# A change to a kernel

A Trainium2 kernel in Tile for eight cores. Each change is traced through the code before it is run; then its result is given, and at the end why.

## The inputs

From the reference program:

~~~python
kernel_name = 'mk_perceiver_d1_seqx_r4_887c45'
~~~

The reference program's inputs, by name, type and shape, before any split over the cores:

~~~text
x: bfloat16 [16, 64, 1024]
ctx_1024: bfloat16 [16, 1601, 256]
mask_SxS2_ff0: bfloat16 [64, 1601]
L0_attn_w_gate: bfloat16 [2752, 1024]
L0_attn_w_up: bfloat16 [2752, 1024]
L0_attn_w_down: bfloat16 [1024, 2752]
L0_ffn_router_w: bfloat16 [8, 1024]
L0_ffn_router_b: bfloat16 [8]
L0_ffn_A: bfloat16 [8, 16, 1024]
L0_ffn_Bm: bfloat16 [8, 1024, 16]
~~~

## The kernel

This version passes the check below.

~~~python
import contextlib
import math
from concourse import mybir
import concourse.bass as bass
from concourse.masks import make_identity
from concourse.libnrt import PhysicalAddress, get_dma_mask_from_physical, logical_to_physical_core_id
A = mybir.AluOpType
F = mybir.ActivationFunctionType
X = mybir.AxisListType.X
BF = mybir.dt.bfloat16
FP = mybir.dt.float32
ALL = [list(range(8))]
T = 1601
NC = 13
TP = NC * 128
I = 2752
NB = 22
KZ = 1376
CH = [(c * 512, min(512, I - c * 512)) for c in range(6)]
EPS = 1e-5
FORCE = False
def input_shard_spec():
    eight = ("core_a", "core_b", "hbm")
    return {
        "x": (eight, None, None),
        "ctx_1024": (eight, None, None),
        "L0_attn_w_gate": (None, eight),
        "L0_attn_w_up": (None, eight),
        "L0_attn_w_down": (eight, None),
    }
def kernel(tc, ins, outs):
    nc = tc.nc
    x_d = ins["x"].rearrange("b s d -> (b s) d")
    ctx_d = ins["ctx_1024"]
    mask_d = ins["mask_SxS2_ff0"][:, :]
    V, S_, G, P = nc.vector, nc.scalar, nc.gpsimd, nc.tensor
    outer = contextlib.ExitStack()
    order = contextlib.ExitStack()
    order.enter_context(tc.manual_schedule(engines={P.engine, S_.engine, V.engine}))
    keep = outer.enter_context(tc.sbuf_pool(name="keep", bufs=1))
    pmisc = outer.enter_context(tc.psum_pool(name="pmisc", bufs=2))
    wreg = outer.enter_context(tc.sbuf_pool(name="wreg", bufs=1))
    ident = keep.tile([128, 128], BF, name="ident")
    negh = keep.tile([128, 1], FP, name="negh")
    ones = keep.tile([128, 1], FP, name="ones")
    x_sb = keep.tile([128, 1024], BF, name="x_sb")
    x1 = keep.tile([128, 1024], FP, name="x1")
    wg = keep.tile([128, 8, I], BF, name="wg")
    t_wd = keep.tile([128, NB, 128], BF, name="t_wd")
    art = keep.tile([128, 8, 136], BF, name="art")
    bmt = keep.tile([128, 128, 8], BF, name="bmt")
    rb = keep.tile([1, 8], BF, name="rb")
    onesb = keep.tile([1, 128], BF, name="onesb")
    rall = keep.tile([128, 32], FP, name="rall")
    res = keep.tile([128, 2, 512], BF, name="res")
    bad = keep.tile([128, 4], FP, name="bad")
    badi = keep.tile([1, 1], mybir.dt.int32, name="badi")
    io = keep.tile([128, 8], FP, name="io")
    dum = keep.tile([128, 1], FP, name="dum")
    warm = keep.tile([128, 128], BF, name="warm")
    xn = keep.tile([128, 1024], BF, name="xn")
    xt = keep.tile([128, 8, 128], BF, name="xt")
    nb = keep.tile([128, 1], FP, name="nb")
    def half():
        return pmisc.tile([128, 1024], BF, name="half", tag="misc")
    def keep_warm(out, n):
        for _ in range(n):
            P.transpose(out[:, 0:128], warm[:], warm[:])
    def stats_done(pool, st, scale, tag):
        mv = pool.tile([128, 2], FP, name="mv" + tag)
        V.bn_aggr(mv[:], st[:])
        ve = pool.tile([128, 1], FP, name="ve" + tag)
        k = 1.0 / (scale * scale)
        V.tensor_scalar(ve[:], mv[:, 1:2], k, EPS * k, op0=A.mult, op1=A.add)
        rs = pool.tile([128, 1], FP, name="rs" + tag)
        G.tensor_tensor(rs[:], ve[:], negh[:], A.pow)
        return mv[:, 0:1], rs[:]
    def q_stats(pool, tag):
        st = pool.tile([128, 2, 6], FP, name="st" + tag)
        for h in range(2):
            V.bn_stats(st[:, h, :], x_sb[:, h * 512:(h + 1) * 512])
        return stats_done(pool, st, 1.0 / math.sqrt(32.0), tag)
    def q_cols(q, mr, c0, c1):
        V.tensor_scalar(q[:, c0:c1], x_sb[:, c0:c1], mr[0], mr[1], op0=A.subtract, op1=A.mult)
    def m_zero(m):
        for par in range(2):
            for b in range(2):
                r0 = par * 64 + b * 32
                V.memset(m[r0:r0 + 32, par::2, (1 - b) * 256:(2 - b) * 256], 0.0)
    def m_ident(m, groups, copy):
        for g in groups:
            o0 = (1 - g % 2) * 64
            copy(m[o0:o0 + 64, g, :].rearrange("p (k s) -> p k s", k=8),
                 ident[o0:o0 + 64, o0:o0 + 64].unsqueeze(1).to_broadcast([64, 8, 64]))
    def m_part(m, mi, q, qp, g, engs):
        par = g % 2
        for b in range(2):
            r0 = par * 64 + b * 32
            for r in range(4):
                h = g * 4 + r
                P.transpose(qp[r0:r0 + 32, r * 64:(r + 1) * 64], q[b * 64:(b + 1) * 64, h * 32:(h + 1) * 32],
                            ident[b * 64:(b + 1) * 64, b * 64:(b + 1) * 64])
        for b in range(2):
            r0 = par * 64 + b * 32
            engs[b](m[r0:r0 + 32, mi, b * 256:(b + 1) * 256], qp[r0:r0 + 32, 0:256])
    def keys(s, si, c2, kp, c0, c1, evac):
        for c in range(c0, c1):
            kk = 128 if c < 12 else 65
            P.transpose(kp[:, (c - c0) * 128:(c - c0) * 128 + kk], c2[0:kk, c].rearrange("p g b d -> p (g b d)"), ident[0:kk, 0:kk])
        n1 = min(T, c1 * 128)
        for par in range(2):
            lo = par * 64
            evac[par](s[lo:lo + 64, 2 * si + par, c0 * 128:n1], kp[lo:lo + 64, 0:n1 - c0 * 128])
    vv = (V.tensor_copy, V.tensor_copy)
    vs = (V.tensor_copy, S_.copy)
    with contextlib.ExitStack() as es:
        att = es.enter_context(tc.sbuf_pool(name="att", bufs=1))
        twp = es.enter_context(tc.sbuf_pool(name="twp", bufs=2))
        ppool = es.enter_context(tc.sbuf_pool(name="pp", bufs=4))
        psc = es.enter_context(tc.psum_pool(name="psc", bufs=2))
        pav = es.enter_context(tc.psum_pool(name="pav", bufs=2))
        s_t = att.tile([128, 8, TP], BF, name="s_t")
        v_t = att.tile([128, NC, 8, 2, 33], BF, name="v_t")
        m_t = att.tile([128, 8, 512], BF, name="m_t")
        q = att.tile([128, 1024], BF, name="q")
        st1 = att.tile([128, 8, 6], FP, name="st1")
        c_t = wreg.tile([128, NC, 2, 256], BF, name="c_t", offset=0)
        c2s = [wreg.tile([128, NC, 2, 2, 32], BF, name="c2_%d" % k, offset=13312 + 3328 * k) for k in range(2)]
        c2s += [wreg.tile([128, NC, 2, 2, 32], BF, name="c2_%d" % k, offset=31232 + 3328 * (k - 2)) for k in range(2, 4)]
        wn_g = wreg.tile([128, NB, 128], BF, name="wn_g", offset=19968)
        wn_u = wreg.tile([128, NB, 128], BF, name="wn_u", offset=25600)
        wn_d = att.tile([128, I], BF, name="wn_d")
        an = att.tile([128, 1024], BF, name="an")
        bn = att.tile([128, 8, 8, 16], BF, name="bn")
        bn2 = att.tile([128, 8, 8, 16], BF, name="bn2")
        rn = att.tile([8, 1024], BF, name="rn")
        nc.sync.dma_start(out=x_sb[:, 0:512], in_=x_d[:, 0:512])
        nc.scalar.dma_start(out=x_sb[:, 512:1024], in_=x_d[:, 512:1024])
        V.memset(dum[:], 0.0)
        S_.activation(dum[:], dum[:], F.Exp)
        V.memset(warm[:], 0.0)
        keep_warm(half(), 36)
        G.memset(ident[:], 0.0)
        G.memset(s_t[:, :, T:TP], 0.0)
        def load_c(c0, c1):
            for b in range(2):
                nc.sync.dma_start(out=c_t[:, c0:c1, b, :],
                                  in_=ctx_d[b, c0 * 128:c1 * 128, :].rearrange("(c p) d -> p c d", p=128))
        load_c(0, 4)
        nc.sync.dma_start(out=s_t[64:128, 0, 0:T], in_=mask_d)
        load_c(4, 8)
        load_c(8, 12)
        nc.sync.dma_start(out=c_t[0:65, 12, :, :], in_=ctx_d[:, 1536:T, :].rearrange("b p d -> p b d"))
        nc.sync.dma_start(out=s_t[0:64, 1, 0:T], in_=mask_d)
        for w, name in ((wn_g, "L0_attn_w_gate"), (wn_u, "L0_attn_w_up")):
            nc.sync.dma_start(out=w[:, 0:21, :], in_=ins[name][0:2688, :].rearrange("(p j) h -> p j h", p=128))
            nc.sync.dma_start(out=w[0:64, 21, :], in_=ins[name][2688:I, :])
        nc.sync.dma_start(out=wn_d[:], in_=ins["L0_attn_w_down"][:, :])
        nc.sync.dma_start(out=an[:], in_=ins["L0_ffn_A"].rearrange("e r d -> (e r) d"))
        nc.sync.dma_start(out=rn[:], in_=ins["L0_ffn_router_w"][:, :])
        nc.sync.dma_start(out=bn[:].rearrange("p e c r -> p e (c r)"),
                          in_=ins["L0_ffn_Bm"].rearrange("e (p c) r -> p e (c r)", p=128))
        for g in range(2, 8):
            lo = (1 - g % 2) * 64
            nc.sync.dma_start(out=s_t[lo:lo + 64, g, 0:T], in_=mask_d)
        nc.sync.dma_start(out=rb[:], in_=ins["L0_ffn_router_b"][:].unsqueeze(0))
        make_identity(nc, ident[:], nomemset=True)
        G.memset(negh[:], -0.5)
        G.memset(ones[:], 1.0)
        G.memset(onesb[:], 1.0)
        G.iota(io[:], pattern=[[1, 8]], base=0, channel_multiplier=0, allow_small_or_imprecise_dtypes=True)
        G.memset(v_t[:, :, :, :, 32:33], 1.0)
        G.memset(t_wd[64:128, NB - 1, :], 0.0)
        m_zero(m_t)
        def values(g, c0, c1, copy):
            if c0 < 12:
                copy(v_t[:, c0:min(c1, 12), g, :, 0:32], c_t[:, c0:min(c1, 12), :, g * 32:(g + 1) * 32])
            if c1 == NC:
                copy(v_t[0:65, 12, g, :, 0:32], c_t[0:65, 12, :, g * 32:(g + 1) * 32])
        def regroup(pr, c0, c1, copy):
            c2 = c2s[pr]
            for b in range(2):
                src = c_t[:, :, b, pr * 64:(pr + 1) * 64].rearrange("p c (g d) -> p c g d", g=2)
                if c0 < 12:
                    copy(c2[:, c0:min(c1, 12), :, b, :], src[:, c0:min(c1, 12)])
                if c1 == NC:
                    copy(c2[0:65, 12, :, b, :], src[0:65, 12])
        def job_keys(pr, c0, c1):
            kp = half()
            keys(s_t, pr, c2s[pr], kp, c0, c1, vv)
        def job_m(g, engs=vv):
            qp = half()
            m_part(m_t, g, q, qp, g, engs)
        mr = q_stats(att, "1")
        m_ident(m_t, (0,), S_.copy)
        regroup(0, 0, 4, V.tensor_copy)
        q_cols(q, mr, 0, 128)
        kp = psc.tile([128, 2048], BF, name="kp", tag="sp")
        for c in range(4):
            P.transpose(kp[:, c * 128:(c + 1) * 128], c2s[0][:, c].rearrange("p g b d -> p (g b d)"), ident[:])
        V.tensor_copy(s_t[0:64, 0, 0:512], kp[0:64, 0:512])
        m_part(m_t, 0, q, half(), 0, vv)
        V.tensor_copy(s_t[64:128, 1, 0:512], kp[64:128, 0:512])
        gg = G.tensor_copy
        for c0, c1 in ((0, 4), (4, 8), (8, NC)):
            values(0, c0, c1, gg)
        m_ident(m_t, (1,), gg)
        regroup(1, 0, NC, gg)
        values(1, 0, NC, gg)
        m_ident(m_t, (2, 3), gg)
        values(2, 0, NC, gg)
        regroup(2, 0, NC, gg)
        values(3, 0, NC, gg)
        m_ident(m_t, (4, 5), gg)
        values(4, 0, NC, gg)
        regroup(3, 0, NC, gg)
        values(5, 0, NC, gg)
        m_ident(m_t, (6, 7), gg)
        values(6, 0, NC, gg)
        values(7, 0, NC, gg)
        gg(bn2[:], bn[:].rearrange("p e c r -> p c e r"))
        jobs = []
        def prep_gu(w, tw):
            for j0 in range(0, NB, 4):
                def job(j0=j0):
                    wp = half()
                    n = 0
                    for j in range(j0, min(j0 + 4, NB)):
                        kk = 128 if j < 21 else 64
                        P.transpose(wp[:, n:n + kk], w[0:kk, j, :], ident[0:kk, 0:kk])
                        n += kk
                    V.tensor_copy(tw[:, j0 * 128:j0 * 128 + n], wp[:, 0:n])
                jobs.append(job)
        def prep_d(w):
            for j0 in range(0, NB, 4):
                def job(j0=j0):
                    wp = half()
                    for n, j in enumerate(range(j0, min(j0 + 4, NB))):
                        src = w[:, j:2688:21] if j < 21 else w[:, 2688:I]
                        P.transpose(wp[0:(128 if j < 21 else 64), n * 128:(n + 1) * 128], src, ident[:])
                    j1 = min(j0 + 4, 21)
                    V.tensor_copy(t_wd[:, j0:j1, :], wp[:, 0:(j1 - j0) * 128].rearrange("p (j h) -> p j h", h=128))
                    if j0 + 4 > 21:
                        V.tensor_copy(t_wd[0:64, 21, :], wp[0:64, (21 - j0) * 128:(22 - j0) * 128])
                jobs.append(job)
        def gather(dst, src):
            with tc.collective(replica_groups=ALL, shared_outs=[dst[:]], sems=1) as cc:
                inc = cc.remote_dma_broadcast_einops(dst[:], src, remote_sem=cc.sems[0], repeat="R p f -> S p R f")
                cc.wait_inc(cc.sems[0], inc, acquire=[dst[:]])
        def expert_weights():
            ap, bp, rp = half(), half(), pav.tile([128, 1024], BF, name="rp", tag="av")
            for h in range(8):
                P.transpose(ap[:, h * 128:(h + 1) * 128], an[:, h * 128:(h + 1) * 128], ident[:])
            for c in range(8):
                P.transpose(bp[:, c * 128:(c + 1) * 128], bn2[:, c].rearrange("p e r -> p (e r)"), ident[:])
            for h in range(8):
                P.transpose(rp[:, h * 8:(h + 1) * 8], rn[:, h * 128:(h + 1) * 128], ident[0:8, 0:8])
            S_.copy(art[:, :, 0:128], ap[:].rearrange("p (h e) -> p h e", h=8))
            S_.copy(bmt[:], bp[:].rearrange("q (c p) -> q p c", c=8))
            S_.copy(art[:, :, 128:136], rp[:, 0:64].rearrange("p (h e) -> p h e", h=8))
            S_.activation(dum[:], dum[:], F.Silu)
            keep_warm(pav.tile([128, 1024], BF, name="wp", tag="av"), 28)
        tw_g = twp.tile([128, I], BF, name="tw_g", tag="tw")
        tw_u = twp.tile([128, I], BF, name="tw_u", tag="tw")
        wus = []
        def gather_u():
            wus.append(wreg.tile([128, 8, I], BF, name="wu", offset=0))
            gather(wus[0], tw_u[:])
        def pair_jobs(pr):
            jobs.append(lambda: job_m(2 * pr))
            jobs.append(lambda: job_m(2 * pr + 1))
            for c0, c1 in ((0, 4), (4, 8), (8, 11), (11, NC)):
                jobs.append(lambda c0=c0, c1=c1: job_keys(pr, c0, c1))
        def job_piece(c0, c1):
            regroup(0, c0, c1, V.tensor_copy)
            job_keys(0, c0, c1)
        def job_first():
            q_cols(q, mr, 128, 512)
            job_m(1)
            q_cols(q, mr, 512, 1024)
        jobs.append(lambda: job_piece(4, 8))
        jobs.append(lambda: job_piece(8, 12))
        jobs.append(lambda: job_piece(12, NC))
        jobs.append(job_first)
        pair_jobs(1)
        prep_gu(wn_g, tw_g)
        pair_jobs(2)
        jobs.insert(len(jobs) - 6, lambda: gather(wg, tw_g[:]))
        prep_gu(wn_u, tw_u)
        pair_jobs(3)
        jobs.append(gather_u)
        prep_d(wn_d)
        units = [(g, c) for g in range(8) for c in range(NC)]
        avs = {}
        def scores(u):
            sp = psc.tile([128, 2, 512], FP, name="sp", tag="sp")
            for k in range(2):
                g, c = units[u + k]
                P.matmul(sp[:, k, :], s_t[:, g, c * 128:(c + 1) * 128], m_t[:, g, :], start=True, stop=True)
            pt = ppool.tile([128, 2, 512], BF, name="pt")
            S_.activation(pt[:], sp[:], F.Exp)
            return pt
        def finish(g):
            av = avs.pop(g)
            rec = rall[:, g * 4:(g + 1) * 4]
            tmp = twp.tile([128, 4, 32], FP, name="tmp")
            V.reciprocal(rec, av[:, :, 32])
            for b in range(2):
                for k in range(2):
                    lo = k * 64
                    V.tensor_tensor(tmp[b * 64:b * 64 + 64].rearrange("p (a k) d -> p a k d", k=2)[:, :, k, :],
                                    av[lo:lo + 64, 2 * b:2 * b + 2, 0:32],
                                    rec[lo:lo + 64, 2 * b:2 * b + 2].unsqueeze(2).to_broadcast([64, 2, 32]), A.mult)
            V.tensor_tensor(x1[:, g * 128:(g + 1) * 128], tmp[:].rearrange("p r d -> p (r d)"),
                            x_sb[:, g * 128:(g + 1) * 128], A.add)
            V.bn_stats(st1[:, g, :], x1[:, g * 128:(g + 1) * 128])
        def apply_v(u, pt, k):
            g, c = units[u + k]
            if c == 0:
                avs[g] = pav.tile([128, 4, 33], FP, name="av", tag="av")
            kk = 128 if c < 12 else 65
            for i in range(4):
                P.matmul(avs[g][:, i, :], pt[0:kk, k, i * 128:(i + 1) * 128], v_t[0:kk, c, g, i // 2, :],
                         start=(c == 0 and i == 0), stop=(c == NC - 1 and i == 3))
            if c == NC - 1:
                finish(g)
            return c == NC - 1
        pend = []
        for u in range(0, len(units), 2):
            pt = scores(u)
            pend += [(u, pt, 0), (u, pt, 1)]
            last = False
            while len(pend) > 4:
                last = apply_v(*pend.pop(0)) or last
            if jobs and u > 0 and not last:
                jobs.pop(0)()
        while pend:
            apply_v(*pend.pop(0))
        assert not jobs
        expert_weights()
        wu = wus[0]
        mean2, rs2 = stats_done(keep, st1, 1.0, "2")
    wdp = outer.enter_context(tc.sbuf_pool(name="wdp", bufs=1))
    wd = wdp.tile([128, 8, NB * 128], BF, name="wd")
    gather(wd, t_wd[:].rearrange("p j h -> p (j h)"))
    def dense(mean, rs, exact, hook=None):
        es = contextlib.ExitStack()
        t = "e" if exact else "f"
        ffn = es.enter_context(tc.sbuf_pool(name="ffn" + t, bufs=1))
        pmm = es.enter_context(tc.psum_pool(name="pmm" + t, bufs=4))
        ptr = es.enter_context(tc.psum_pool(name="ptr" + t, bufs=2))
        def norm_t(src, mean, rs, second):
            if second is not V:
                V.scalar_tensor_tensor(nb[:], mean, -1.0, rs, op0=A.mult, op1=A.mult)
            V.tensor_scalar(xn[:, 0:512], src[:, 0:512], mean, rs, op0=A.subtract, op1=A.mult)
            if second is V:
                V.tensor_scalar(xn[:, 512:1024], src[:, 512:1024], mean, rs, op0=A.subtract, op1=A.mult)
            else:
                S_.activation(xn[:, 512:1024], src[:, 512:1024], F.Identity, bias=nb[:], scale=rs)
            for k, eng in ((0, V.tensor_copy), (1, V.tensor_copy if second is V else S_.copy)):
                tp = ptr.tile([128, 1024], BF, name="tp", tag="tp")
                for h in range(4):
                    P.transpose(tp[:, h * 128:(h + 1) * 128], xn[:, (4 * k + h) * 128:(4 * k + h + 1) * 128], ident[:])
                eng(xt[:, 4 * k:4 * k + 4, :], tp[:, 0:512].rearrange("p (h n) -> p h n", h=4))
        norm_t(x1, mean, rs, V)
        s = ffn.tile([128, I], BF, name="s")
        sT = ffn.tile([128, NB, 128], BF, name="sT")
        ab = ffn.tile([128, I], BF, name="ab")
        u_ = ffn.tile([128, I], BF, name="u_")
        junk = ffn.tile([128, I], BF, name="junk")
        acc = ffn.tile([128, 6], FP, name="acc")
        unit = ffn.tile([128, 1], FP, name="unit")
        mid = ffn.tile([128, 17], FP, name="mid")
        cnt = ffn.tile([128, 24], FP, name="cnt")
        dd = ffn.tile([128, 24], FP, name="dd")
        stp = ffn.tile([128, 16], FP, name="stp")
        lim = ffn.tile([128, 12], FP, name="lim")
        def count(n, at, col, start=0.0):
            V.tensor_scalar(junk[:, 0:n], ab[:, 0:n], at, start, op0=A.is_le, op1=A.add, accum_out=cnt[:, col:col + 1])
            return cnt[:, col:col + 1]
        def bisect(steps, n, k):
            for i, w in enumerate(steps):
                V.tensor_scalar(dd[:, i:i + 1], count(n, mid[:, i:i + 1], i), float(k), -0.5, op0=A.is_lt, op1=A.add)
                V.scalar_tensor_tensor(mid[:, i + 1:i + 2], dd[:, i:i + 1], stp[:, i:i + 1], mid[:, i:i + 1],
                                       op0=A.mult, op1=A.add)
            return mid[:, len(steps):len(steps) + 1]
        def search_start(n, start, steps):
            V.reduce_sum(unit[:], acc[:, 0:(n + 511) // 512], axis=X)
            V.tensor_scalar(unit[:], unit[:], 1.0 / n, None, op0=A.mult)
            V.tensor_scalar(mid[:, 0:1], unit[:], start, None, op0=A.mult)
            for i, w in enumerate(steps):
                G.tensor_scalar(stp[:, i:i + 1], unit[:], 2.0 * w, None, op0=A.mult)
        def secant(t, n, k):
            lo, hi, slope, inv = (lim[:, i:i + 1] for i in range(4, 8))
            V.scalar_tensor_tensor(lo, unit[:], -0.1, t, op0=A.mult, op1=A.add)
            V.scalar_tensor_tensor(hi, unit[:], 0.1, t, op0=A.mult, op1=A.add)
            cl = count(n, lo, 16)
            ch = count(n, hi, 17)
            V.tensor_scalar(dd[:, 17:18], cl, -1.0, float(k), op0=A.mult, op1=A.add)
            V.tensor_tensor(dd[:, 16:17], ch, cl, A.subtract)
            V.tensor_scalar(dd[:, 16:17], dd[:, 16:17], 1.0, 5.0, op0=A.max, op1=A.mult)
            V.reciprocal(inv, dd[:, 16:17])
            V.tensor_tensor(slope, inv, unit[:], A.mult)
            V.scalar_tensor_tensor(lim[:, 8:9], dd[:, 17:18], slope, lo, op0=A.mult, op1=A.add)
            V.tensor_scalar(inv, slope, -float(n) / I, None, op0=A.mult)
            return lim[:, 8:9], inv
        def newton(t, inv, i, damp):
            slope = inv
            if damp != 1.0:
                slope = lim[:, i - 8:i - 7]
                G.tensor_scalar(slope, inv, damp, None, op0=A.mult)
            V.scalar_tensor_tensor(lim[:, i:i + 1], count(I, t, i, -float(KZ)), slope, t, op0=A.mult, op1=A.add)
            return lim[:, i:i + 1]
        def project(w, c0, n):
            ps = pmm.tile([128, 512], FP, name="ps")
            for h in range(8):
                P.matmul(ps[:, 0:n], xt[:, h, :], w[:, h, c0:c0 + n], start=(h == 0), stop=(h == 7))
            return ps
        for k, (c0, n) in enumerate(CH):
            ps = project(wg, c0, n)
            S_.activation(s[:, c0:c0 + n], ps[:, 0:n], F.Silu)
            S_.activation(ab[:, c0:c0 + n], s[:, c0:c0 + n], F.Abs, accum_out=acc[:, k:k + 1])
            if not exact and k == 0:
                search_start(512, 0.8, (0.4, 0.2, 0.1))
                th = bisect((0.4, 0.2, 0.1), 512, 256)
            if not exact and k == 2:
                th, inv = secant(th, 1536, 768)
        if exact:
            search_start(I, 1.0, [0.5 ** k for k in range(1, 17)])
            th = bisect([0.5 ** k for k in range(1, 17)], I, KZ)
        else:
            for i, damp in ((9, 1.0), (10, 0.7), (11, 0.5)):
                th = newton(th, inv, i, damp)
        dps = []
        def down(q, j0):
            if j0 == 0:
                dps.append(pmm.tile([128, 512], FP, name="ps"))
            a, b = ((0, 4), (4, 6), (6, 8))[q]
            for j in range(j0, min(j0 + 4, NB)):
                kk = 128 if j < 21 else 64
                P.matmul(dps[q][:, 0:(b - a) * 128].rearrange("p (r h) -> p r h", r=b - a), sT[0:kk, j, :],
                         wd[0:kk, a:b, j * 128:(j + 1) * 128], start=(j == 0), stop=(j == NB - 1))
        def blocks(k):
            j0 = 4 * k
            tp = ptr.tile([128, 1024], BF, name="tp", tag="tp")
            j1 = min(j0 + 4, 21)
            for n, j in enumerate(range(j0, min(j0 + 4, NB))):
                kk = 128 if j < 21 else 64
                P.transpose(tp[0:kk, n * 128:(n + 1) * 128], u_[:, j * 128:j * 128 + kk], ident[:])
            S_.copy(sT[:, j0:j1, :], tp[:, 0:(j1 - j0) * 128].rearrange("p (j n) -> p j n", n=128))
            if j0 + 4 > 21:
                S_.copy(sT[0:64, 21, :], tp[0:64, (21 - j0) * 128:(22 - j0) * 128])
        def up(k):
            c0, n = CH[k]
            ps = project(wu, c0, n)
            if k < 3:
                S_.copy(u_[:, c0:c0 + n], ps[:, 0:n])
                G.tensor_tensor(u_[:, c0:c0 + n], u_[:, c0:c0 + n], s[:, c0:c0 + n], A.mult)
            return ps
        def select(k, ps):
            c0, n = CH[k]
            if k < 3:
                V.scalar_tensor_tensor(u_[:, c0:c0 + n], ab[:, c0:c0 + n], th, u_[:, c0:c0 + n], op0=A.is_gt, op1=A.mult)
            else:
                V.tensor_tensor(u_[:, c0:c0 + n], ps[:, 0:n], s[:, c0:c0 + n], A.mult)
        def mask(k):
            c0, n = CH[k]
            V.scalar_tensor_tensor(s[:, c0:c0 + n], ab[:, c0:c0 + n], th, s[:, c0:c0 + n], op0=A.is_gt, op1=A.mult)
        pss = [up(k) for k in range(4)]
        if hook:
            hook()
        select(0, None)
        mask(3)
        select(3, pss[3])
        select(1, None)
        blocks(0)
        pss.append(up(4))
        blocks(3)
        blocks(1)
        mask(4)
        mask(5)
        select(4, pss[4])
        select(2, None)
        pss.append(up(5))
        select(5, pss[5])
        blocks(2)
        down(0, 0)
        blocks(4)
        down(0, 4)
        blocks(5)
        for j0 in (8, 12, 16, 20):
            down(0, j0)
        st2 = ffn.tile([128, 4, 6], FP, name="st2")
        def residual(q):
            a, b = ((0, 512), (512, 768), (768, 1024))[q]
            V.tensor_tensor(x1[:, a:b], dps[q][:, 0:b - a], x1[:, a:b], A.add)
            for c in range(a, b, 256):
                V.bn_stats(st2[:, c // 256, :], x1[:, c:c + 256])
        if not exact:
            V.tensor_scalar(lim[:, 0:1], unit[:], 2.0 ** -7, None, op0=A.mult)
            V.scalar_tensor_tensor(lim[:, 2:3], th, 2.0 ** -6, lim[:, 0:1], op0=A.mult, op1=A.max)
            V.tensor_tensor(lim[:, 0:1], th, lim[:, 2:3], A.subtract)
            V.tensor_tensor(lim[:, 1:2], th, lim[:, 2:3], A.add)
            below, above = count(I, lim[:, 0:1], 18), count(I, lim[:, 1:2], 19)
            V.tensor_scalar(bad[:, 2:3], below, float(KZ), None, op0=A.is_lt)
            V.tensor_scalar(bad[:, 3:4], above, float(KZ), None, op0=A.is_ge)
            jk = ffn.tile([128, 32], FP, name="jk")
            V.tensor_scalar(jk[:], rall[:], 1e-30, None, op0=A.is_gt, op1=A.add, accum_out=bad[:, 0:1])
            V.tensor_scalar(jk[:], rall[:], 1e30, None, op0=A.is_lt, op1=A.add, accum_out=bad[:, 1:2])
            good = ffn.tile([128, 1], FP, name="good")
            V.reduce_sum(good[:], bad[:], axis=X)
            V.tensor_scalar(good[:], good[:], 65.5, None, op0=A.is_gt)
            fp = ptr.tile([128, 1], FP, name="fp", tag="tp")
            P.matmul(fp[0:1, :], good[:], ones[:], start=True, stop=True)
            V.tensor_copy(badi[:], fp[0:1, :])
        for q in (1, 2):
            for j0 in range(0, NB, 4):
                down(q, j0)
        for q in range(3):
            residual(q)
        keep_warm(half(), 34)
        norm_t(x1, *stats_done(ffn, st2, 1.0, "3"), S_)
        hp = pmm.tile([128, 512], FP, name="ps")
        for h in range(8):
            P.matmul(hp[:, 0:136], xt[:, h, :], art[:, h, :], start=(h == 0), stop=False)
        P.matmul(hp[:, 128:136], onesb[:], rb[:], start=False, stop=True)
        lg = hp[:, 128:136]
        keep_warm(half(), 24)
        top = ffn.tile([128, 8], FP, name="top")
        idx = ffn.tile([128, 8], mybir.dt.uint32, name="idx")
        idf = ffn.tile([128, 2], FP, name="idf")
        gt = ffn.tile([128, 2], FP, name="gt")
        we = ffn.tile([128, 4, 8], FP, name="we")
        V.max(top[:], lg)
        V.tensor_tensor(gt[:, 0:1], top[:, 0:1], top[:, 1:2], A.subtract)
        S_.activation(gt[:, 1:2], gt[:, 0:1], F.Tanh, scale=0.5)
        V.max_index(idx[:], top[:], lg)
        V.tensor_copy(idf[:], idx[:, 0:2])
        for k in range(2):
            V.tensor_scalar(we[:, k, :], io[:], idf[:, k:k + 1], 0.25, op0=A.is_equal, op1=A.mult)
        V.tensor_tensor(we[:, 2, :], we[:, 0, :], we[:, 1, :], A.subtract)
        V.tensor_tensor(we[:, 3, :], we[:, 0, :], we[:, 1, :], A.add)
        V.scalar_tensor_tensor(we[:, 0, :], we[:, 2, :], gt[:, 1:2], we[:, 3, :], op0=A.mult, op1=A.add)
        hw = ffn.tile([128, 8, 16], BF, name="hw")
        V.tensor_tensor(hw[:], hp[:, 0:128].rearrange("p (e r) -> p e r", e=8),
                        we[:, 0, :].unsqueeze(2).to_broadcast([128, 8, 16]), A.mult)
        tp = ptr.tile([128, 1024], BF, name="tp", tag="tp")
        P.transpose(tp[:, 0:128], hw[:].rearrange("p e r -> p (e r)"), ident[:])
        hwt = ffn.tile([128, 128], BF, name="hwt")
        V.tensor_copy(hwt[:], tp[:, 0:128])
        for h in range(2):
            op = pmm.tile([128, 512], FP, name="ps")
            P.matmul(op[:], hwt[:], bmt[:, h * 64:(h + 1) * 64, :].rearrange("q p c -> q (p c)"), start=True, stop=True)
            V.tensor_tensor(res[:, h, :], op[:], x1[:, h * 512:(h + 1) * 512], A.add)
        es.close()
    def attention_exact():
        es = contextlib.ExitStack()
        fa = es.enter_context(tc.sbuf_pool(name="fa", bufs=1))
        ps_ = es.enter_context(tc.psum_pool(name="fps", bufs=1))
        qe = fa.tile([128, 1024], BF, name="qe")
        q_cols(qe, q_stats(fa, "x"), 0, 1024)
        sp = fa.tile([128, 2, TP], BF, name="spe")
        vp = fa.tile([128, NC, 2, 2, 33], BF, name="vpe")
        c2 = fa.tile([128, NC, 2, 2, 32], BF, name="c2e")
        mp = fa.tile([128, 2, 512], BF, name="mpe")
        pr_ = fa.tile([128, TP], BF, name="pre")
        pT = fa.tile([128, NC, 128], BF, name="pTe")
        sm = fa.tile([128, 8], FP, name="sme")
        tm = fa.tile([128, 32], FP, name="tme")
        st = fa.tile([128, 8, 6], FP, name="ste")
        m_zero(mp)
        m_ident(mp, range(2), V.tensor_copy)
        V.memset(sp[:, :, T:TP], 0.0)
        V.memset(vp[:, :, :, :, 32:33], 1.0)
        V.memset(pr_[:, T:TP], 0.0)
        nc.sync.dma_start(out=sp[64:128, 0, 0:T], in_=mask_d)
        nc.sync.dma_start(out=sp[0:64, 1, 0:T], in_=mask_d)
        for pr in range(4):
            for b in range(2):
                for g in range(2):
                    col = pr * 64 + g * 32
                    nc.sync.dma_start(out=c2[:, 0:12, g, b, :],
                                      in_=ctx_d[b, 0:1536, col:col + 32].rearrange("(c p) d -> p c d", p=128))
                    nc.sync.dma_start(out=c2[0:65, 12, g, b, :], in_=ctx_d[b, 1536:T, col:col + 32])
            for g in range(2):
                V.tensor_copy(vp[:, 0:12, g, :, 0:32], c2[:, 0:12, g])
                V.tensor_copy(vp[0:65, 12, g, :, 0:32], c2[0:65, 12, g])
            kp = ps_.tile([128, 2048], BF, name="kpe", tag="big")
            keys(sp, 0, c2, kp, 0, NC, vv)
            for g in range(2):
                m_part(mp, g, qe, half(), 2 * pr + g, vv)
            for g in range(2):
                for i in range(4):
                    sc = ps_.tile([128, 4, 512], FP, name="sce", tag="sc")
                    for k in range(4):
                        n = min(512, T - k * 512)
                        P.matmul(sc[:, k, 0:n], mp[:, g, i * 128:(i + 1) * 128], sp[:, g, k * 512:k * 512 + n],
                                 start=True, stop=True)
                        V.reduce_max(sm[:, k:k + 1], sc[:, k, 0:n], axis=X)
                    V.reduce_max(sm[:, 4:5], sm[:, 0:4], axis=X)
                    V.tensor_scalar(sm[:, 5:6], sm[:, 4:5], -1.0, None, op0=A.mult)
                    for k in range(4):
                        n = min(512, T - k * 512)
                        S_.activation(pr_[:, k * 512:k * 512 + n], sc[:, k, 0:n], F.Exp, bias=sm[:, 5:6])
                    for c0, c1 in ((0, 4), (4, 8), (8, 12), (12, NC)):
                        tp = half()
                        for c in range(c0, c1):
                            P.transpose(tp[:, (c - c0) * 128:(c - c0 + 1) * 128], pr_[:, c * 128:(c + 1) * 128], ident[:])
                        V.tensor_copy(pT[:, c0:c1, :], tp[:, 0:(c1 - c0) * 128].rearrange("p (c n) -> p c n", n=128))
                    av = pmisc.tile([128, 33], FP, name="ave", tag="misc")
                    b = i // 2
                    for c in range(NC):
                        kk = 128 if c < 12 else 65
                        P.matmul(av[:], pT[0:kk, c, :], vp[0:kk, c, g, b, :], start=(c == 0), stop=(c == NC - 1))
                    V.reciprocal(sm[:, 6:7], av[:, 32:33])
                    for k in range(2):
                        lo, bo = k * 64, b * 64
                        col = ((2 * pr + g) * 4 + (i % 2) * 2 + k) * 32
                        V.tensor_scalar(tm[bo:bo + 64, :], av[lo:lo + 64, 0:32], sm[lo:lo + 64, 6:7], None, op0=A.mult)
                        V.tensor_tensor(x1[bo:bo + 64, col:col + 32], tm[bo:bo + 64, :], x_sb[bo:bo + 64, col:col + 32], A.add)
        for g in range(8):
            V.bn_stats(st[:, g, :], x1[:, g * 128:(g + 1) * 128])
        out = stats_done(keep, st, 1.0, "y")
        es.close()
        return out
    every = tc.dram_tile([2, 8, 128, 512], BF, name="every")
    o_d = outs[0].rearrange("(r b) s d -> (b s) r d", r=8)
    for h in range(2):
        nc.sync.dma_start(out=every[h].rearrange("r p f -> p r f"),
                          in_=wg[:, h, 0:512].unsqueeze(1).to_broadcast([128, 8, 512]))
    coll = tc.collective(replica_groups=ALL, shared_outs=[every[:]], sems=2)
    ccs = []
    dense(mean2, rs2, False, lambda: ccs.append(coll.__enter__()))
    cc = ccs[0]
    order.close()
    if FORCE:
        V.memset(badi[:], 0)
    ok = nc.values_load(badi[0:1, 0:1], min_val=0, max_val=128)
    with tc.If(ok < 128, preferred_fallthrough_block=False):
        dense(*attention_exact(), True)
    for arm in tc.SwitchCoreId([mybir.EngineType.Pool], n=128):
        me = arm.logical % 8
        chip = [logical_to_physical_core_id(arm.logical - me + r) for r in range(8)]
        to = PhysicalAddress.from_phys(chip[0])
        masks = [get_dma_mask_from_physical(chip[r], chip[0]) for r in range(8)]
        if not me:
            cc.wait_entry_barrier(synchronizes=[])
        for h in range(2):
            if me:
                cc.remote_dma(every[h, me], res[:, h], remote_sem=cc.sems[h], pid=to.pnc, routing_id=to.rid,
                              dma_engine_mask=masks[me])
            else:
                cc.wait_inc(cc.sems[h], sum(bin(m).count("1") for m in masks[1:]), acquire=[every[h]])
    coll.__exit__(None, None, None)
    for h in range(2):
        nc.sync.dma_start(out=o_d[:, 0, h * 512:(h + 1) * 512], in_=res[:, h])
    for h in range(2):
        (nc.sync, nc.scalar)[h].dma_start(out=o_d[:, 1:8, h * 512:(h + 1) * 512], in_=every[h, 1:8].rearrange("r p f -> p r f"))
    outer.close()
~~~

## The check

Each version is built for the chip and then run in the instruction-level simulator with its race detector on. The run must end, and the outputs must be finite and agree with the reference within bounds. A version can fail by a data race, a semaphore race, a deadlock, NaN or inf, wrong values, a read of memory that it has not written, or a refusal by the build. The simulator fills memory that was never written with NaN and refuses most reads of bytes that still belong to an earlier tile. Tile gives a tile its slot at its first write; tiles of one tag take their slots in the order in which the code first writes them, while other ready work may be reordered; a deadlock over slots is found when the kernel is built. The race detector takes semaphore waits and drains, with what follows from them, as order. Queue order serves between TensorE's matmuls and transposes, except in the row-tile case below; on another engine it does not order a compute instruction's write after an earlier compute instruction's read, whatever the distance. It also counts as data races, when nothing orders them, two engines on one PSUM bank and 32-partition quadrant, reads included; two matmuls from different row tiles of one tiling mode into one bank and quadrant; and two Pool instructions in which different Q7 cores both read or both write the same 16 partitions, the cores being counted from each operand's start partition. A wait on an engine's compute instruction covers its earlier compute instructions. Most reads of SBUF or PSUM bytes last written under another tensor's name are refused, padding included.

## Change 1, to the kernel above

~~~diff
--- before.py
+++ after.py
@@ -53,6 +53,7 @@
     onesb = keep.tile([1, 128], BF, name="onesb")
     rall = keep.tile([128, 32], FP, name="rall")
     res = keep.tile([128, 2, 512], BF, name="res")
+    every = keep.tile([128, 2, 8, 512], BF, name="every")
     bad = keep.tile([128, 4], FP, name="bad")
     badi = keep.tile([1, 1], mybir.dt.int32, name="badi")
     io = keep.tile([128, 8], FP, name="io")
@@ -623,11 +624,7 @@
         out = stats_done(keep, st, 1.0, "y")
         es.close()
         return out
-    every = tc.dram_tile([2, 8, 128, 512], BF, name="every")
     o_d = outs[0].rearrange("(r b) s d -> (b s) r d", r=8)
-    for h in range(2):
-        nc.sync.dma_start(out=every[h].rearrange("r p f -> p r f"),
-                          in_=wg[:, h, 0:512].unsqueeze(1).to_broadcast([128, 8, 512]))
     coll = tc.collective(replica_groups=ALL, shared_outs=[every[:]], sems=2)
     ccs = []
     dense(mean2, rs2, False, lambda: ccs.append(coll.__enter__()))
@@ -647,13 +644,13 @@
             cc.wait_entry_barrier(synchronizes=[])
         for h in range(2):
             if me:
-                cc.remote_dma(every[h, me], res[:, h], remote_sem=cc.sems[h], pid=to.pnc, routing_id=to.rid,
+                cc.remote_dma(every[:, h, me], res[:, h], remote_sem=cc.sems[h], pid=to.pnc, routing_id=to.rid,
                               dma_engine_mask=masks[me])
             else:
-                cc.wait_inc(cc.sems[h], sum(bin(m).count("1") for m in masks[1:]), acquire=[every[h]])
+                cc.wait_inc(cc.sems[h], sum(bin(m).count("1") for m in masks[1:]), acquire=[every[:, h]])
     coll.__exit__(None, None, None)
     for h in range(2):
         nc.sync.dma_start(out=o_d[:, 0, h * 512:(h + 1) * 512], in_=res[:, h])
     for h in range(2):
-        (nc.sync, nc.scalar)[h].dma_start(out=o_d[:, 1:8, h * 512:(h + 1) * 512], in_=every[h, 1:8].rearrange("r p f -> p r f"))
+        (nc.sync, nc.scalar)[h].dma_start(out=o_d[:, 1:8, h * 512:(h + 1) * 512], in_=every[:, h, 1:8])
     outer.close()
~~~

### Trace

1. Hunks in order.
 - `keep` gains `every`, an SBUF tile [128, 2, 8, 512] BF: 2·8·512·2 = 16384 bytes per partition.
 - The DRAM tile `every` goes, with the two DMAs that filled `every[h]` for all r in 0..7 from `wg[:, h, 0:512]`.
 - `cc.remote_dma` now targets `every[:, h, me]`, and `acquire` names `every[:, h]`; `sems[h]` is unchanged.
 - The last DMAs read `every[:, h, 1:8]`, without a rearrange.

2. Shapes. `every[:, h, me]` is [128, 512], matching `res[:, h]`. `every[:, h, 1:8]` is [128, 7, 512], against `o_d[:, 1:8, ...]`, which is p, r, 512. Partitions come from dim 0 in each pattern, as the Trainium skill's SBUF page requires, so the operands agree.

3. Space: does 16384 more bytes fit? Small tiles are rounded to 32 bytes.
 - `keep`: ident 256, negh and ones 64, x_sb 2048, x1 4096, wg 44032, t_wd 5632, art 2176, bmt 2048, rb 32, onesb 256, rall 128, res 2048, every 16384, bad/badi/io/dum 128, warm 256, xn 2048, xt 2048, nb 32, and two sets of statistics 192. Sum 83904.
 - `wreg`: the furthest end is wu, 8·2752·2 = 44032.
 - `att`: s_t 26624, v_t 13728, m_t 8192, q 2048, st1 192, wn_d 5504, an, bn, bn2 and rn 8192, statistics 160. Sum 64640.
 - `twp`: 2·5504 + 2·512 = 12032. `pp`: 4·2048 = 8192.
 - Total 83904 + 44032 + 64640 + 12032 + 8192 = 212800.
 The Trainium skill's SBUF page gives about 208 KiB usable. The named tiles leave very little. Any builder constants are unseen, so the printed tiles fit, but narrowly.

4. Later phase: `att`, `twp` and `pp` have closed. `wdp` holds 8·2816·2 = 45056, and 83904 + 44032 + 45056 = 172992. `ffn` has five tiles of about 5.5 KiB, 27648 bytes, and under 2 KiB of small ones. That remains below 204 KiB. `fa`, about 25 KiB, also fits once `ffn` has closed.

5. Who writes `every` on core 0? For me = 1..7, each sender's arm runs `cc.remote_dma(every[:, h, me], res[:, h], ...)` towards `chip[0]`. Rows 1..7 of each h therefore arrive on core 0. `cc.wait_inc(cc.sems[h], ..., acquire=[every[:, h]])` waits for the sum of the senders' mask bits, and `masks[1:]` covers those seven senders. Row 0 stays unwritten and is not read, since the last DMA takes 1:8. On core 0 the rows read are covered.

6. Who writes `every` on cores 1..7? `to = PhysicalAddress.from_phys(chip[0])` is the only destination. Core 3, for example, sends `res[:, 0]` and `res[:, 1]` to core 0's slot 3 and receives nothing, since no arm names another `pid`. Its own `every` had one writer before: the removed loop copying `wg` into all eight rows. After the change no instruction on core 3 puts data into its own `every`.

7. Does core 3 then read it? The final loop stands after `coll.__exit__` and outside `tc.SwitchCoreId`, so `in_=every[:, h, 1:8]` executes on all eight cores. On core 3 that is 7·512 elements per partition for each h, with no local or remote write behind them. Could `shared_outs=[every[:]]` or `acquire` count as a fill? Neither moves data; `acquire` only declares ownership. The data on the gathers' `dst` comes from the broadcast itself, which reaches each core, whereas this collective reaches only core 0.

8. Could those bytes hold another tile's finite data? `every` lives in `keep`, bufs=1, open from the start, and no earlier tile is printed at that place. The bytes are the never-written fill, NaN, and the DMA carries them to `o_d[:, 1:8]`. Before, the `wg` fill supplied finite stand-ins there.

9. The removed DMAs read `wg` before `dense`; no later write to `wg` depended on them. Races: on core 0 the remote writes land in a tile that no local instruction touches before the wait, and the sender's `res` writes are tracked. The collective is still entered through the hook, and the entry barrier is still awaited by core 0. No order is lost there.

10. Weighing. The SBUF space is tight, with an unseen constant as a lesser risk of a build refusal. The certain fault on every schedule is step 7: cores 1..7 read `every[:, h, 1:8]`, which nothing wrote after the fill was removed. The forecast is a read of never-written memory, whose value would also appear as NaN in those cores' outputs.

Verdict before the run: it reads memory that it has not written, or goes out of bounds (chance of passing: 10 in 100).

### Result

The version read memory that it had not written, or went out of bounds.

~~~text
concourse.bass_interp.WorkerFailure: Worker process crashed during simulation: 5 (exit code 1), 8 (exit code 1)
Worker 5 raised RuntimeError: Attempt to read data for sbuf tensor every_118 (id: 19) accessed memory that's uninitialized
(The other workers' errors are in this exception's `raised`, and on stderr.)
~~~

## Trying a fix

Steps 6 and 7 found this fault: `every_118` in worker 5's message is the SBUF tile `every`, read by the last DMAs without a fill. The repair writes rows 1:8 locally, on every core, before `coll` is entered, so that no fill can overwrite arriving rows.

~~~diff
--- before.py
+++ after.py
@@ -626,4 +626,5 @@
         return out
     o_d = outs[0].rearrange("(r b) s d -> (b s) r d", r=8)
+    G.memset(every[:], 0.0)
     coll = tc.collective(replica_groups=ALL, shared_outs=[every[:]], sems=2)
     ccs = []
~~~

The memset gives every core finite bytes in all 16384 bytes per partition, and core 0's rows 1:8 are then replaced by the senders. It stands before `coll.__enter__()`, so the collective's entry should order it before remote writes. No space is added, and the build already accepted the tile. The remaining risk is a race or a wrong count on the SBUF destination that the crash hid; it weighs little beside the closed fault. Chance of passing: 87 in 100.

The patched version passed the check.

The pass confirms that rows 1:8 of `every` now hold written bytes when the last DMAs read them, and that the SBUF destination and its counts pass the check; the patched version was not run on a chip. The patch cures the fault and keeps the move to SBUF. "on every core" is too wide: core 0's read rows come from its senders. Row 0 is filled but not read. The zeros are stand-ins, as the bytes of `wg` were before: on cores 1 to 7 the fill makes the read defined and brings no other core's result. `G.memset(every[:, :, 1:8], 0.0)` would cover the reads.

## Why change 1 failed

The rule is the check's: bytes that a DMA reads from SBUF must have been written on the core that reads them, and a send to core 0 writes nothing on the other seven. Before the change, the two DMAs from `wg` ran on all eight cores, and cores 1 to 7 needed them for the final read. On a chip, cores 1 to 7 would send leftover SBUF bytes to their `o_d[:, 1:8]`; whether anyone uses those rows is not printed, so harm there is unclear.

The trace in hindsight. The forecast was right. Steps 6 and 7 decided it: one destination core, but a final read on all cores. Step 3's count holds: the terms for `keep` give 83904, and 212800 against about 208 KiB leaves very little. The run settles the space doubt: a program was built and simulated, so the tile fitted. Step 8's statement that the DMA carries NaN to `o_d[:, 1:8]`, and step 10's that NaN would also appear in the outputs, did not come about: the read itself was refused. Step 7 is loose in saying that `acquire` only declares ownership: it makes the core's later reads and writes of the named bytes wait for the announced count. Step 5 is loose in the same place: `cc.wait_inc` itself holds nothing, and it is core 0's final reads that wait for the count. It still moves no data, so step 7's conclusion stands, and the patched version passed once a local write stood in front of the collective.

To carry over. When a buffer's initial fill is removed, list for every core who writes the rows it later reads, above all where data is sent to one core but the read runs on all.
